# A change to a kernel

A Trainium2 kernel in raw Bass for eight cores. Each change is traced through the code before it is run; then its result is given, and at the end why.

## The inputs

From the reference program:

~~~python
kernel_name = 'mk_sandwich_d1_jaxref_1024_4b3356'
def setup_inputs(seed: int = 0):
    np.random.seed(seed)
    _w = jnp.asarray
    def _L0_attn_setup():
        import jax, jax.numpy as jnp
        import numpy as np
        B, S, D = (4, 2048, 1024)
        key = jax.random.key(seed)
        ks = jax.random.split(key, 7)
        s = 1.0 / np.sqrt(D)
        return {'x': jax.random.normal(ks[0], (B, S, D), dtype=jnp.float32), 'Wq': jax.random.normal(ks[1], (D, D), dtype=jnp.float32) * s, 'bq': jnp.zeros((D,), dtype=jnp.float32), 'Wk': jax.random.normal(ks[2], (D, D), dtype=jnp.float32) * s, 'bk': jnp.zeros((D,), dtype=jnp.float32), 'Wv': jax.random.normal(ks[3], (D, D), dtype=jnp.float32) * s, 'bv': jnp.zeros((D,), dtype=jnp.float32)}
    _L0_attn_in = _L0_attn_setup()
    def _L0_ffn_setup():
        import jax, jax.numpy as jnp
        import numpy as np
        from jax import lax
        DIM = 1024
        N_EXPERTS = 16
        TOPK = 4
        N_GROUPS = 4
        TOPK_GROUPS = 2
        ROUTE_SCALE = 1.0
        INTER = 512
        SHARED_INTER = 2 * INTER
        def _gate(x, gate_w):
            T = x.shape[0]
            logits = x @ gate_w.T
            scores = jax.nn.softmax(logits.astype(jnp.float32), axis=-1)
            original_scores = scores
            g = scores.reshape(T, N_GROUPS, N_EXPERTS // N_GROUPS)
            group_scores = g.max(axis=-1)
            _, gidx = lax.top_k(group_scores, TOPK_GROUPS)
            gmask = jnp.zeros_like(group_scores).at[jnp.arange(T)[:, None], gidx].set(1.0)
            masked = (g * gmask[..., None]).reshape(T, N_EXPERTS)
            _, indices = lax.top_k(masked, TOPK)
            weights = jnp.take_along_axis(original_scores, indices, axis=1)
            weights = weights * ROUTE_SCALE
            return (weights.astype(x.dtype), indices)
        key = jax.random.key(seed)
        ks = jax.random.split(key, 8)
        s = lambda fan_in: 1.0 / np.sqrt(fan_in)
        return {'x': jax.random.normal(ks[0], (2, 1024, DIM), dtype=jnp.float32), 'gate_w': jax.random.normal(ks[1], (N_EXPERTS, DIM), dtype=jnp.float32) * s(DIM), 'w1': jax.random.normal(ks[2], (N_EXPERTS, DIM, INTER), dtype=jnp.float32) * s(DIM), 'w2': jax.random.normal(ks[3], (N_EXPERTS, INTER, DIM), dtype=jnp.float32) * s(INTER), 'w3': jax.random.normal(ks[4], (N_EXPERTS, DIM, INTER), dtype=jnp.float32) * s(DIM), 'ws1': jax.random.normal(ks[5], (DIM, SHARED_INTER), dtype=jnp.float32) * s(DIM), 'ws2': jax.random.normal(ks[6], (SHARED_INTER, DIM), dtype=jnp.float32) * s(SHARED_INTER), 'ws3': jax.random.normal(ks[7], (DIM, SHARED_INTER), dtype=jnp.float32) * s(DIM)}
    _L0_ffn_in = _L0_ffn_setup()
    _d = {
        "L0_attn_x": _L0_attn_in["x"],
        "L0_attn_Wq": _L0_attn_in["Wq"],
        "L0_attn_bq": _L0_attn_in["bq"],
        "L0_attn_Wk": _L0_attn_in["Wk"],
        "L0_attn_bk": _L0_attn_in["bk"],
        "L0_attn_Wv": _L0_attn_in["Wv"],
        "L0_attn_bv": _L0_attn_in["bv"],
        "L0_ffn_gate_w": _L0_ffn_in["gate_w"],
        "L0_ffn_w1": _L0_ffn_in["w1"],
        "L0_ffn_w2": _L0_ffn_in["w2"],
        "L0_ffn_w3": _L0_ffn_in["w3"],
        "L0_ffn_ws1": _L0_ffn_in["ws1"],
        "L0_ffn_ws2": _L0_ffn_in["ws2"],
        "L0_ffn_ws3": _L0_ffn_in["ws3"],
    }
    _x0 = _d["L0_attn_x"]
    _d["L0_attn_x"] = jax.random.normal(jax.random.fold_in(jax.random.key(seed), 1), (16, 2048, 1024), dtype=_x0.dtype)
    del _x0
    return _d
~~~

## The kernel

This version passes the check below. Parts that the changes do not touch are left out, as marked.

~~~python
import numpy as np
import contextlib
import concourse.bass as bass
import concourse.mybir as mybir
from concourse.bass_utils import run_bass_kernel_spmd
F32 = mybir.dt.float32
BF16 = mybir.dt.bfloat16
F16 = mybir.dt.float16
I32 = mybir.dt.int32
U32 = mybir.dt.uint32
AF = mybir.ActivationFunctionType
ALU = mybir.AluOpType
AX = mybir.AxisListType
P = 128
D = 1024
DS = D // P
INTER = 512
NEXP = 16
TOPK = 4
EPS = 1e-5
NCORES = 8
NB = 2
S = 2048
TT = S // P
NT = NB * TT
NTOK = NB * S
CH = 512
NCH = S // CH
ISQ = 1.0 / 32.0
FAR = 4096
XC = D + 2 * NEXP
RS = 6
RT = (NTOK * TOPK - 256) // 256 + NEXP
NI = 2 * RT
NBLK = NTOK // 256
NA = 6
UNITS = [("A", k) for k in range(NA)] + [("R", i) for i in range(RT)] + [("B", k) for k in range(NA, NBLK)]
NU = len(UNITS)
FIRST_B = NA + RT
HALVES = [1 if kind == "R" else 2 for kind, _ in UNITS]
H0 = [sum(HALVES[:n]) for n in range(NU)]
PAIRS = []
for _n in range(FIRST_B, NU + 1):
    if _n > FIRST_B:
        PAIRS.append((_n, UNITS[_n - 1][1], "B"))
    if _n - FIRST_B < NA:
        PAIRS.append((_n, _n - FIRST_B, "A"))
COMB = [2 * blk + q for _, blk, _ in PAIRS for q in range(2)]
def roots_at(p):
    turn, _, kind = PAIRS[p]
    return (turn, 2) if kind == "B" else (turn + 1, 1)
def norm_at(p):
    return roots_at(p + 1) if p + 1 < len(PAIRS) else (NU, 3)
class Chain:
    def __init__(self, eng, sem):
        self.eng = eng
        self.sem = sem
        self.n = 0
    def after(self, instruction):
        instruction.then_inc(self.sem, 1)
        self.n += 1
        self.eng.wait_ge(self.sem, self.n)
def y_bank(n, q, dh):
    c = 4 * n + 2 * q + dh
    return 5 + c % 2 if n < NA else 4 + c % 3
def y_before(n, q, dh):
    for c in range(4 * n + 2 * q + dh - 1, -1, -1):
        m, r = divmod(c, 4)
        if y_bank(m, r // 2, r % 2) == y_bank(n, q, dh):
            return m, r // 2, r % 2
    return None
def build():
    nc = bass.Bass("TRN2", target_bir_lowering=False, dynamic_dma_scratch_size=8192)
    x_in = nc.dram_tensor("x", [NTOK, D], F32, kind="ExternalInput").ap()
    Wq = nc.dram_tensor("Wq", [D, D], F32, kind="ExternalInput").ap()
    Wk = nc.dram_tensor("Wk", [D, D], F32, kind="ExternalInput").ap()
    Wv = nc.dram_tensor("Wv", [D, D], F32, kind="ExternalInput").ap()
    bqd = nc.dram_tensor("bq", [DS, P], F32, kind="ExternalInput").ap()
    bkd = nc.dram_tensor("bk", [DS, P], F32, kind="ExternalInput").ap()
    bvd = nc.dram_tensor("bv", [1, D], F32, kind="ExternalInput").ap()
    gate_w = nc.dram_tensor("gate_w", [NEXP, D], F32, kind="ExternalInput").ap()
    w1 = nc.dram_tensor("w1", [NEXP, D, INTER], F32, kind="ExternalInput").ap()
    w2 = nc.dram_tensor("w2", [NEXP, INTER, D], F32, kind="ExternalInput").ap()
    w3 = nc.dram_tensor("w3", [NEXP, D, INTER], F32, kind="ExternalInput").ap()
    ws1 = nc.dram_tensor("ws1", [D, 2 * INTER], F32, kind="ExternalInput").ap()
    ws2 = nc.dram_tensor("ws2", [2 * INTER, D], F32, kind="ExternalInput").ap()
    ws3 = nc.dram_tensor("ws3", [D, 2 * INTER], F32, kind="ExternalInput").ap()
    out_t = nc.dram_tensor("out", [NTOK, D], F32, kind="ExternalOutput").ap()
    x1d = nc.dram_tensor("x1d", [NTOK, D], F32, kind="Internal").ap()
    xn2d = nc.dram_tensor("xn2d", [NTOK, XC // 2], F32, kind="Internal").ap()
    zd = nc.dram_tensor("zd", [NTOK, D], F32, kind="Internal").ap()
    wb1 = nc.dram_tensor("wb1", [NEXP * P, 4096], BF16, kind="Internal").ap()
    wb3 = nc.dram_tensor("wb3", [NEXP * P, 4096], BF16, kind="Internal").ap()
    wb2 = nc.dram_tensor("wb2", [NEXP * P, 4096], BF16, kind="Internal").ap()
    with contextlib.ExitStack() as ctx:
        ent = ctx.enter_context
        def sb(name, cols, dt):
            return ent(nc.sbuf_tensor(name, [P, cols], dt))
# ... lines 99 to 113 left out
        EK = sb("EK", NT * TOPK, F32)
        bvr = sb("bvr", D, F32)
        urep = sb("urep", D, BF16)
        XNB = sb("XNB", 2048, BF16)
        XS = sb("XS", 2048, F32)
        RA = sb("RA", 16384, F32)
        RV = sb("RV", 16384, BF16)
        RG = sb("RG", 8192, F32)
        RX = sb("RX", 16384, BF16)
        RM = sb("RM", 8192, BF16)
        RT_ = sb("RT", 8192, BF16)
        PS = ent(nc.psum_tensor("PS", [P, 4096], F32))
        def sem(name):
            return ent(nc.semaphore(name))
        def ring(name, n):
            return [sem(f"{name}{i}") for i in range(n)]
# ... lines 130 to 141 left out
        v_lmax, v_ek, v_mm, v_p1, v_pos, v_I, v_idx = [sem("v_" + n) for n in ("lmax", "ek", "mm", "p1", "pos", "I", "idx")]
        v_mul, v_y, v_z, v_w, v_stc, v_mc = [sem("v_" + n) for n in ("mul", "y", "z", "w", "stc", "mc")]
        s_setup, s_wvT, s_sd1, s_xnT, s_u, s_M, s_G, s_exp = [sem("s_" + n) for n in ("setup", "wvT", "sd1", "xnT", "u", "M", "G", "exp")]
        s_sda, s_sdb, s_xn2, s_xfT, s_lg, s_lexp = [sem("s_" + n) for n in ("sda", "sdb", "xn2", "xfT", "lg", "lexp")]
# ... lines 146 to 180 left out
        smask = RVf[:, 3328:3840]
        cmp79 = RVf[:, 3840:3840 + RT * NEXP]
        o_ = 3840 + RT * NEXP
        posf = RVf[:, o_:o_ + 128]
        pdf = RVf[:, o_ + 128:o_ + 256]
# ... lines 186 to 191 left out
        one_e = RVf[:, o_ + 576:o_ + 592]
        wif = RVf[:, o_ + 672:o_ + 672 + RT]
        lof = RVf[:, o_ + 752:o_ + 752 + NI]
        los = RVf[:, o_ + 912:o_ + 912 + NI]
# ... lines 196 to 209 left out
        lidx = XNBf[:, 704:704 + NI].bitcast(I32)
        widx = XNBf[:, 864:864 + RT].bitcast(I32)
        SW1, SW3, SW2 = RX[:, 0:8192], RX[:, 8192:16384], RM
        W1, W3, W2 = RAb[:, 0:4096], RAb[:, 4096:8192], RAb[:, 8192:12288]
        silu = [RA[:, 6144 + i * 1024:6144 + (i + 1) * 1024] for i in range(2)]
        ab = [RAb[:, 16384 + i * 2048:16384 + (i + 1) * 2048] for i in range(2)]
        Y = [RA[:, 10240 + i * 1024:10240 + (i + 1) * 1024] for i in range(4)]
        Xg = [RT_[:, i * 2 * XC:(i + 1) * 2 * XC] for i in range(3)]
        XT = [XS[:].bitcast(BF16)[:, i * 2048:(i + 1) * 2048] for i in range(2)]
        oh = gtmp[:, 0:RT * NEXP]
        wsl = gtmp[:, RT * NEXP:RT * NEXP + NI]
        eti = gtmp[:, RT * NEXP + 160:RT * NEXP + 160 + RT]
        picked = [gtmp[:, RT * NEXP + 240 + i * NEXP:RT * NEXP + 240 + (i + 1) * NEXP] for i in range(4)]
        acc = [RG[:, i * 1024:(i + 1) * 1024] for i in range(8)]
        x1l = [RVf[:, i * 1024:(i + 1) * 1024] for i in range(8)]
        def chance(n, h):
            return Xg[n % 3][:, h * XC + D:(h + 1) * XC].bitcast(F32)
        def bank(i, w=1):
            return PS[:, i * 512:(i + w) * 512]
        def bankb(i):
            return PS[:, i * 512:(i + 1) * 512].bitcast(BF16)
        def rows(t, i, n=P):
            return t[i * n:(i + 1) * n, :]
        def blocks(ap, a):
            return ap.rearrange("p (a t) -> p a t", a=a)
        def col(ap, i):
            return ap[:, i:i + 1]
        def mean(s):
            return lnm[:, 4 * s:4 * s + 1]
        def var(s):
            return lnm[:, 4 * s + 1:4 * s + 2]
        def rstd(s):
            return lnm[:, 4 * s + 2:4 * s + 3]
        def mrstd(s):
            return lnm[:, 4 * s + 3:4 * s + 4]
        def xnb(gti):
            if gti < TT:
                return xnb0[:, gti * D:(gti + 1) * D]
            return XNB[:, (gti % 2) * D:(gti % 2 + 1) * D]
        def xs(gti):
            if gti < TT:
                return XS0[:, (gti % 4) * D:(gti % 4 + 1) * D]
            return XS[:, (gti % 2) * D:(gti % 2 + 1) * D]
        def xs_landed(eng, gti):
            if gti < TT:
                eng.wait_ge(d_x0[gti % 4], 16 * (gti // 4 + 1))
            else:
                eng.wait_ge(d_x1[gti % 2], 16 * ((gti - TT) // 2 + 1))
        def y_evicted(eng, n, q, dh):
# ... lines 259 to 265 left out
            else:
                eng.wait_ge(v_z, 4 * (n - FIRST_B) + 2 * q + dh + 1)
        def xg_landed(eng, n):
            routed = UNITS[n][0] == "R"
            turns = [m for m in range(n % 3, n + 1, 3) if (UNITS[m][0] == "R") == routed]
            eng.wait_ge((d_xg if routed else d_xs)[n % 3], 32 * len(turns))
        def y_free(eng, m):
            j = m - 2 * NA
            if j >= 4:
                eng.wait_ge(d_add[j % 4], 16 * (j // 4))
            elif m >= 4:
                eng.wait_ge(d_y[m % 4], 16 * (m // 4))
        def front_stored(eng):
            for k in range(4):
                eng.wait_ge(d_y[k], 16 * len(range(k, 2 * NA, 4)))
            eng.wait_ge(d_zero, 16 * (NT - 2 * NA))
        def all_added(eng):
            for k in range(4):
                eng.wait_ge(d_add[k], 16 * len(range(k, NI, 4)))
        @block.sync
        def _(q):
# ... lines 287 to 298 left out
            def load_residual(i):
                q.dma_start(out=xr[i % 4], in_=rows(x_in, i)).then_inc(d_xr[i % 4], 16)
            def store_xn2(i):
                q.wait_ge(g_xb, i + 1)
                q.dma_start(out=rows(xn2d, i)[:, 0:D // 2], in_=xn2b[i % 2].bitcast(F32)).then_inc(d_xns[i % 2], 16)
            def store_chances(b):
                q.wait_ge(v_ek, b + 1)
                q.dma_start(out=xn2d[b * S:(b + 1) * S, D // 2:XC // 2].rearrange("(t p) c -> p t c", p=P),
                            in_=Sc[:, b * 256:(b + 1) * 256].rearrange("p (t c) -> p t c", t=TT)
                            ).then_inc(d_pb, 16)
# ... lines 309 to 336 left out
            def load_rows(n):
                q.wait_ge(t_x, 2 * (n - 3) + 2)
                for k in range(2):
                    q.wait_ge(d_xns[k], 16 * (NT // 2))
                for h in range(2):
                    q.dma_start(out=Xg[n % 3][:, h * XC:h * XC + D].bitcast(F32),
                                in_=rows(xn2d, 2 * UNITS[n][1] + h)[:, 0:D // 2]).then_inc(d_xs[n % 3], 16)
            def store_y(n):
                for h in range(2):
                    m = 2 * n + h
                    q.wait_ge(s_y, 4 * n + 2 * h + 2)
                    q.dma_start(out=rows(zd, m), in_=Y[m % 4]).then_inc(d_y[m % 4], 16)
            def load_x1(c):
                q.dma_start(out=x1l[c % 8], in_=rows(x1d, COMB[c])).then_inc(d_x1l[c % 8], 16)
            def load_sum(c):
                q.dma_start(out=acc[c % 8], in_=rows(zd, COMB[c])).then_inc(d_z[c % 8], 16)
# ... lines 353 to 366 left out
            for c in range(8):
                load_x1(c)
            loaded = FIRST_B
            while loaded < FIRST_B + 3:
                load_rows(loaded)
                loaded += 1
# ... lines 373 to 384 left out
                    if c >= 3 and c + 5 < NT:
                        q.wait_ge(d_out[(c - 3) % 8], 16 * ((c - 3) // 8 + 1))
                        load_x1(c + 5)
            for i in range(8):
                q.wait_ge(d_out[i], 16 * NT // 8)
        @block.gpsimd
        def _(g):
            own = Chain(g, g_own)
            last_w, last_x = g.to_reg(NEXP * P - 1), g.to_reg(NTOK - 1)
            for W, dst, landed in ((Wq, Wq_b, d_wq), (Wk, Wk_b, d_wk), (Wv, Wv_b, d_wv)):
                for h in range(2):
                    g.dma_start(out=blocks(dst, DS)[:, 4 * h:4 * h + 4, :],
                                in_=W[512 * h:512 * h + 512, :].rearrange("(a p) d -> p a d", p=P)).then_inc(landed, 16)
            g.memset(identb[:], 0.0)
            g.memset(identf[:], 0.0)
            g.memset(epsc[:], EPS)
            own.after(g.iota(smx[:, 0:16].bitcast(I32), pattern=[[1, 16]], base=0, channel_multiplier=0))
            own.after(g.tensor_copy(iota16[:], smx[:, 0:16].bitcast(I32)))
            own.after(g.iota(smx[:, 0:1].bitcast(I32), pattern=[[1, 1]], base=0, channel_multiplier=1))
            g.tensor_copy(pcol[:], smx[:, 0:1].bitcast(I32))
            g.affine_select(out=identb[:], in_=identb[:], compare_op=ALU.not_equal,
                            fill=1.0, base=0, pattern=[[-1, P]], channel_multiplier=1)
            g.affine_select(out=identf[:], in_=identf[:], compare_op=ALU.not_equal,
                            fill=1.0, base=0, pattern=[[-1, P]], channel_multiplier=1).then_inc(g_const, 1)
            def convert(k):
                e, piece = divmod(k, 3)
                if k >= 4:
                    g.wait_ge(d_cast[k % 4], 16 * (k // 4))
                src, dst, na = ((w1, wb1, 8), (w3, wb3, 8), (w2, wb2, 4))[piece]
                g.dma_start(out=rows(dst, e).rearrange("p (a i) -> p a i", a=na),
                            in_=src[e].rearrange("(a p) i -> p a i", p=P)).then_inc(d_cast[k % 4], 16)
            turns = iter(range(3 * NEXP))
            def convert_next(ready, value):
                g.wait_ge(ready, value)
                convert(next(turns))
            for j in (10, 13, 16):
                convert_next(t_V, j)
            for b in range(NB):
                if b == 1:
                    for j in (1, 4, 7, 10, 13):
                        convert_next(t_V, TT + j)
                for j in (1, 6, 11, 16, 21, 26):
                    convert_next(t_G, b * NCH * DS + j)
                for j in (1, 2, 4, 5, 7, 8, 10, 11, 13, 14, 15):
                    convert_next(t_sc, b * TT + j)
                if b == 1:
                    g.wait_ge(v_n1, NT)
                    g.memset(Lt, 1.0)
                    g.memset(onesb, 1.0)
                    own.after(g.iota(iotai, pattern=[[1, NI]], base=0, channel_multiplier=0))
                    g.tensor_copy(iota158, iotai)
                    own.after(g.tensor_copy(iotah, iotai))
                    g.iota(iotai[:, 0:TT], pattern=[[P, TT]], base=1, channel_multiplier=1)
                    own.after(g.iota(iotai[:, TT:NT], pattern=[[-P, TT]], base=-1, channel_multiplier=-1))
                    g.tensor_copy(tv, iotai[:, 0:NT])
                    g.affine_select(out=Lt, in_=Lt, compare_op=ALU.is_gt, fill=0.0, base=0,
                                    pattern=[[1, P]], channel_multiplier=-1).then_inc(g_late, 1)
                    g.wait_ge(t_sc, NT)
                    g.wait_ge(t_G, 2 * NCH * DS)
                    for W, dst, na in ((ws1, SW1, 8), (ws3, SW3, 8), (ws2, SW2, 8)):
                        for h in range(2):
                            g.dma_start(out=blocks(dst[:, 0:8192], na)[:, 4 * h:4 * h + 4, :],
                                        in_=W[512 * h:512 * h + 512, :].rearrange("(a p) d -> p a d", p=P)
                                        ).then_inc(d_sw, 16)
                for kb in range(TT):
                    i = b * TT + kb
                    g.wait_ge(s_xn2, i + 1)
                    if i >= 2:
                        g.wait_ge(d_xns[kb % 2], 16 * (i // 2))
                    g.tensor_copy(xn2b[kb % 2], tb[kb % 2]).then_inc(g_xb, 1)
                    if b == 0 and kb in (1, 4, 7, 10, 13, 15):
                        convert(next(turns))
            assert next(turns, None) is None
            for k in range(2):
                g.wait_ge(d_xns[k], 16 * (NT // 2))
            g.memset(zeros, 0.0).then_inc(g_zero, 1)
            def load_w(dst, src, i, landed):
                g.indirect_dma_start(out=dst, out_offset=None, in_=src,
                                     in_offset=bass.IndirectOffsetOnAxis(ap=col(widx, i), axis=0),
                                     bounds_check=last_w, oob_is_err=False).then_inc(landed, 16)
            def gather_x(n):
                i = UNITS[n][1]
                g.wait_ge(t_x, 2 * (n - 3) + 2)
                if i >= 3:
                    g.wait_ge(v_w, i - 1)
                for h in range(2):
                    g.indirect_dma_start(out=Xg[n % 3][:, h * XC:(h + 1) * XC].bitcast(F32), out_offset=None, in_=xn2d,
                                         in_offset=bass.IndirectOffsetOnAxis(ap=col(lidx, 2 * i + h), axis=0),
                                         bounds_check=last_x, oob_is_err=False).then_inc(d_xg[n % 3], 16)
            g.wait_ge(v_idx, 1)
            for k in range(4):
                g.wait_ge(d_cast[k], 16 * 3 * NEXP // 4)
            g.wait_ge(d_pb, 32)
            g.wait_ge(t_av, NT)
            def add_y(i, h):
                m = 2 * (NA + i) + h
                g.wait_ge(s_y, 4 * NA + 2 * i + h + 1)
                g.wait_ge(v_y, 2 * i + h + 1)
                j = 2 * i + h
                if j == 0:
                    front_stored(g)
                elif h == 0:
                    g.wait_ge(d_add[(j - 2) % 4], 16 * ((j - 2) // 4 + 1))
                    g.wait_ge(d_add[(j - 1) % 4], 16 * ((j - 1) // 4 + 1))
                g.indirect_dma_start(out=zd, out_offset=bass.IndirectOffsetOnAxis(ap=col(lidx, 2 * i + h), axis=0),
                                     in_=Y[m % 4], in_offset=None, bounds_check=last_x, oob_is_err=False,
                                     compute_op=ALU.add).then_inc(d_add[j % 4], 16)
            gather_x(NA)
            load_w(W1, wb1, 0, d_w1)
            gather_x(NA + 1)
            load_w(W3, wb3, 0, d_w3)
            load_w(W2, wb2, 0, d_w2)
            gather_x(NA + 2)
            g.wait_ge(t_h1, 2 * (H0[NA] + 1))
            load_w(W1, wb1, 1, d_w1)
            for i in range(RT):
                n = NA + i
                if i >= 1:
                    g.wait_ge(t_y, 4 * n)
                    load_w(W2, wb2, i, d_w2)
                if i + 1 < RT:
                    g.wait_ge(t_h3, 2 * (H0[n] + 1))
                    load_w(W3, wb3, i + 1, d_w3)
                if i >= 1:
                    add_y(i - 1, 0)
                    add_y(i - 1, 1)
                if i + 2 < RT:
                    g.wait_ge(t_h1, 2 * (H0[n + 1] + 1))
                    load_w(W1, wb1, i + 2, d_w1)
                if i + 3 < RT:
                    gather_x(n + 3)
            add_y(RT - 1, 0)
            add_y(RT - 1, 1)
            for c in range(NT):
                g.wait_ge(s_nrm, c + 1)
                g.wait_ge(d_x1l[c % 8], 16 * (c // 8 + 1))
                g.tensor_tensor(out=x1l[c % 8], in0=acc[c % 8], in1=x1l[c % 8], op=ALU.add).then_inc(g_o, 1)
        @block.tensor
        def _(t):
            t.wait_ge(d_small, 64)
            t.wait_ge(g_const, 1)
            t.transpose(bank(7)[:, 0:8], RA[0:DS, 12288:12288 + P], identf[0:DS, 0:DS])
            t.transpose(bank(7)[:, 8:16], RA[0:DS, 13312:13312 + P], identf[0:DS, 0:DS])
            for j in range(DS):
                ins = t.transpose(bank(7)[:, 16 + j * 16:32 + j * 16], RA[0:NEXP, 14336 + j * P:14336 + (j + 1) * P],
                                  identf[0:NEXP, 0:NEXP])
            ins.then_inc(t_setup, 1)
            def rows_T(gti):
                t.wait_ge(v_n1, gti + 1)
                if gti < TT:
                    if gti < 2:
                        t.wait_ge(s_wvT, 7 + gti)
                    else:
                        t.wait_ge(s_xnT, gti - 1)
                else:
                    t.wait_ge(s_xnT, gti)
                pb = 6 + gti % 2 if gti < TT else 7
                for a in range(DS):
                    ins = t.transpose(bankb(pb)[:, a * P:(a + 1) * P], xnb(gti)[:, a * P:(a + 1) * P], identb[:])
                ins.then_inc(t_T, 1)
            def values(gti):
                tile = gti % TT
                t.wait_ge(s_xnT, gti + 1)
                if gti == 0:
                    t.wait_ge(s_wvT, DS)
                if gti >= 2:
                    t.wait_ge(v_V, gti - 1)
                if tile < 2 and gti >= TT:
                    t.wait_ge(v_x1, gti - 1)
                for eh in range(2):
                    for dt in range(DS):
                        ins = t.matmul(bank(2 * (gti % 2) + eh), xnT[:, dt * S + tile * P:dt * S + (tile + 1) * P],
                                       WvT[:, dt * D + eh * 512:dt * D + (eh + 1) * 512],
                                       start=(dt == 0), stop=(dt == DS - 1))
                ins.then_inc(t_V, 1)
            def project(b):
                for cc in range(NCH):
                    for j in range(DS):
                        k = (b * NCH + cc) * DS + j
                        if k >= 2:
                            t.wait_ge(s_G, k - 1)
                        if k < 2:
                            t.wait_ge(s_M, 16)
                            t.wait_ge(s_xnT, TT)
                        if b == 1 and cc == 0 and j < 2:
                            t.wait_ge(s_xfT, TT)
                        for dt in range(DS):
                            ins = t.matmul(bank(4 + k % 2), M[:, dt * D + j * P:dt * D + (j + 1) * P],
                                           xnT[:, dt * S + cc * CH:dt * S + (cc + 1) * CH],
                                           start=(dt == 0), stop=(dt == DS - 1))
                        ins.then_inc(t_G, 1)
            def scores(b):
                for qb in range(TT):
                    i = b * TT + qb
                    if qb == 0:
                        t.wait_ge(s_G, (b + 1) * NCH * DS)
                        t.wait_ge(v_V, (b + 1) * TT)
                    if qb >= 2:
                        t.wait_ge(s_exp, i - 1)
                    if b == 1 and qb == 1:
                        t.wait_ge(s_lg, TT)
                    for kc in range(4):
                        for dt in range(DS):
                            ins = t.matmul(bank(4 * (qb % 2) + kc), GT[:, dt * S + qb * P:dt * S + (qb + 1) * P],
                                           xnT[:, dt * S + kc * CH:dt * S + (kc + 1) * CH],
                                           start=(dt == 0), stop=(dt == DS - 1))
                    ins.then_inc(t_sc, 1)
            def attend(b, kb):
                i = b * TT + kb
                if kb == 0:
                    t.wait_ge(s_exp, (b + 1) * TT - 1)
                if kb >= 2:
                    t.wait_ge(v_x1, i - 1)
                for qc in range(TT):
                    if kb == 0:
                        t.wait_ge(v_vs, b * TT + qc + 1)
                    for dh in range(2):
                        ins = t.matmul(bank(2 * (kb % 2) + dh), Ab[:, qc * S + kb * P:qc * S + (kb + 1) * P],
                                       V[:, qc * D + dh * 512:qc * D + (dh + 1) * 512],
                                       start=(qc == 0), stop=(qc == TT - 1))
                ins.then_inc(t_av, 1)
            def gate_T(i):
                t.wait_ge(s_xn2, i + 1)
                if i >= 1:
                    t.wait_ge(s_xfT, i)
                for a in range(DS):
                    ins = t.transpose(bank(4 + a // 4)[:, (a % 4) * P:(a % 4 + 1) * P],
                                      tb[i % 2][:, a * P:(a + 1) * P], identf[:])
                ins.then_inc(t_gt, 1)
            def gate_mm(i):
                t.wait_ge(s_xfT, i + 1)
                if i >= 1:
                    t.wait_ge(s_lg, i)
                for a in range(DS):
                    ins = t.matmul(bank(6)[:, 0:NEXP], xfT[:, a * P:(a + 1) * P],
                                   gwT[:, a * NEXP:(a + 1) * NEXP], start=(a == 0), stop=(a == DS - 1))
                ins.then_inc(t_gm, 1)
            def attend_all(b):
                for kb in range(TT):
                    i = b * TT + kb
                    attend(b, kb)
                    if b == 0 and kb >= 1:
                        rows_T(TT + kb - 1)
                    if kb >= 2:
                        gate_T(i - 2)
                    if kb >= 3:
# ... lines 631 to 701 left out
            def hidden(n, hf, first):
# ... lines 703 to 710 left out
                W = (W1 if first else W3) if kind == "R" else (SW1 if first else SW3)
# ... lines 712 to 726 left out
            def down(n):
# ... lines 728 to 731 left out
                W = W2 if kind == "R" else SW2
# ... lines 733 to 747 left out
            def slots(tt):
                t.wait_ge(v_I, tt + 1)
                for k in range(4):
                    ins = t.matmul(bank(4)[:, 0:NI], Jb[tt % RS][:, k * P:(k + 1) * P],
                                   I2[tt % RS][:, k * NI:(k + 1) * NI],
                                   start=(tt == 0 and k == 0), stop=(tt == NT - 1 and k == 3))
                ins.then_inc(t_oh, 1)
            def slot_run(first, count):
                for tt in range(first, first + count):
                    slots(tt)
# ... lines 758 to 803 left out
        def _(s):
# ... lines 805 to 807 left out
            def sd(slot, ready, done, n=1):
                s.wait_ge(*ready)
                if n == 1:
                    s.activation(rstd(slot), var(slot), AF.Sqrt, bias=col(epsc, 0)).then_inc(done, 1)
                else:
                    v4 = lnm[:, 4 * slot:4 * (slot + n)].rearrange("p (s c) -> p s c", c=4)
                    s.activation(v4[:, :, 2:3], v4[:, :, 1:2], AF.Sqrt, bias=col(epsc, 0)).then_inc(done, 1)
            def take_xnT(gti):
                tile = gti % TT
                s.wait_ge(t_T, gti + 1)
                pb = 6 + gti % 2 if gti < TT else 7
                s.copy(blocks(xnT[:], DS)[:, :, tile * P:(tile + 1) * P], blocks(bankb(pb), DS)).then_inc(s_xnT, 1)
# ... lines 820 to 835 left out
            def soft(b):
                for qb in range(TT):
                    i = b * TT + qb
                    s.wait_ge(v_nb, i + 1)
                    if b == 0 and qb == 0:
                        s.wait_ge(t_M, 16)
                    s.activation(Ab[:, qb * S:(qb + 1) * S], bank(4 * (qb % 2), 4), AF.Exp,
                                 bias=col(smx, 8 + i % 2), scale=ISQ, accum_out=col(smx, 4 + i % 2)).then_inc(s_exp, 1)
            def take_xfT(i):
                s.wait_ge(t_gt, i + 1)
                if i >= 1:
                    s.wait_ge(t_gm, i)
                s.copy(xfT[:, 0:512], bank(4))
                s.copy(xfT[:, 512:1024], bank(5)).then_inc(s_xfT, 1)
            def take_logits(i):
                s.wait_ge(t_gm, i + 1)
                s.copy(Sc[:, i * NEXP:(i + 1) * NEXP], bank(6)[:, 0:NEXP]).then_inc(s_lg, 1)
            def normalize(i):
                sd(4 + i % 2, (v_stb, i + 1), s_sdb)
                s.wait_ge(v_mb, i + 1)
                if i >= 2:
                    s.wait_ge(t_gt, i - 1)
                    s.wait_ge(g_xb, i - 1)
                s.activation(tb[i % 2], xr[i % 4], AF.Identity, bias=mrstd(4 + i % 2),
                             scale=rstd(4 + i % 2)).then_inc(s_xn2, 1)
# ... lines 861 to 908 left out
            def take_XT(n, q):
                s.wait_ge(t_x, 2 * n + q + 1)
                if n >= 2:
                    s.wait_ge(t_h3, 2 * (H0[n - 2] + HALVES[n - 2]))
                s.copy(blocks(XT[n % 2], DS)[:, :, q * P:(q + 1) * P], blocks(bankb(7), DS)).then_inc(s_xT, 1)
            def silus(n, hf):
                hh = H0[n] + hf
                for j in range(2):
                    s.wait_ge(t_h1, 2 * hh + j + 1)
                    if hh >= 2:
                        s.wait_ge(v_mul, 2 * (hh - 2) + j + 1)
                    s.activation(silu[hh % 2][:, j * 512:(j + 1) * 512], bank(j), AF.Silu).then_inc(s_silu, 1)
            def take_y(n):
                kind, i = UNITS[n]
                for q in range(2):
                    m = 2 * n + q
                    for dh in range(2 if kind == "A" else 1):
                        s.wait_ge(t_y, 4 * n + 2 * q + dh + 1)
                        y_free(s, m)
                        if kind == "A":
                            s.copy(Y[m % 4][:, dh * 512:(dh + 1) * 512], bank(y_bank(n, q, dh))).then_inc(s_y, 1)
                        else:
                            s.wait_ge(v_w, i + 2)
                            s.activation(Y[m % 4][:, 0:512], bank(y_bank(n, q, 0)), AF.Copy,
                                         scale=col(wsl, 2 * i + q)).then_inc(s_y, 1)
# ... lines 934 to 946 left out
            for n in range(NU):
# ... lines 948 to 950 left out
                if n == 0:
                    take_xfT(30)
                    take_logits(29)
                if 1 <= n <= FIRST_B:
                    take_y(n - 1)
                combined(n, 1)
# ... lines 957 to 974 left out
        def _(v):
            own = Chain(v, v_own)
            def stats(slot, src, done):
                v.bn_stats(lnb[:, 12 * slot:12 * slot + 6], src[:, 0:512])
                own.after(v.bn_stats(lnb[:, 12 * slot + 6:12 * slot + 12], src[:, 512:1024]))
                v.bn_aggr(lnm[:, 4 * slot:4 * slot + 2], lnb[:, 12 * slot:12 * slot + 12]).then_inc(done, 1)
            def inverse(slot, ready):
                v.wait_ge(*ready)
                own.after(v.reciprocal(rstd(slot), rstd(slot)))
                return v.tensor_scalar(out=mrstd(slot), in0=mean(slot), scalar1=rstd(slot), scalar2=-1.0,
                                       op0=ALU.mult, op1=ALU.mult)
            def stats1(gti):
                xs_landed(v, gti)
                stats(gti % 2, xs(gti), v_st1)
            def norm1(gti):
                own.after(inverse(gti % 2, (s_sd1, gti + 1)))
                if gti >= TT + 2:
                    v.wait_ge(t_T, gti - 1)
                v.tensor_scalar(out=xnb(gti), in0=xs(gti), scalar1=rstd(gti % 2), scalar2=mrstd(gti % 2),
                                op0=ALU.mult, op1=ALU.add).then_inc(v_n1, 1)
            def key_share(gti):
                v.wait_ge(v_n1, gti + 1)
                if gti >= 1:
                    v.wait_ge(v_r, gti)
                out = junk if gti < TT else xs(gti).bitcast(BF16)[:, 0:D]
                v.scalar_tensor_tensor(out=out, in0=xnb(gti), scalar=1.0, in1=urep[:], op0=ALU.mult, op1=ALU.mult,
                                       accum_out=col(rq, gti)).then_inc(v_r, 1)
            def take_V(gti):
                tile = gti % TT
                v.wait_ge(t_V, gti + 1)
                if gti == 0:
                    v.wait_ge(d_small, 64)
                v.tensor_tensor(out=V[:, tile * D:(tile + 1) * D], in0=bank(2 * (gti % 2), 2), in1=bvr[:],
                                op=ALU.add).then_inc(v_V, 1)
            def peak(i):
                nm, t1, nb = col(smx, i % 2), col(smx, 2 + i % 2), col(smx, 8 + i % 2)
                v.wait_ge(t_sc, i + 1)
                own.after(v.reduce_max(nm, bank(4 * (i % 2), 4), axis=AX.X, negate=True))
                own.after(v.tensor_tensor(out=t1, in0=nm, in1=col(rq, i), op=ALU.subtract))
                v.tensor_scalar(out=nb, in0=t1, scalar1=col(rq, i), scalar2=ISQ, op0=ALU.add, op1=ALU.mult).then_inc(v_nb, 1)
            def scale_V(i):
                tile = i % TT
                v.wait_ge(s_exp, i + 1)
                own.after(v.reciprocal(col(smx, 6 + i % 2), col(smx, 4 + i % 2)))
                v.tensor_scalar(out=V[:, tile * D:(tile + 1) * D], in0=V[:, tile * D:(tile + 1) * D],
                                scalar1=col(smx, 6 + i % 2), scalar2=None, op0=ALU.mult).then_inc(v_vs, 1)
            def soft(b):
                for qb in range(TT):
                    peak(b * TT + qb)
                    if qb >= 1:
                        scale_V(b * TT + qb - 1)
                scale_V(b * TT + TT - 1)
# ... lines 1027 to 1077 left out
                own.after(v.tensor_copy(gi2, gi8.rearrange("p (k c) -> p k c", c=8)[:, :, 0:2]))
                i4 = iota16[:, 0:4].rearrange("p (o g) -> p o g", o=1).to_broadcast([P, TT, 4])
                for c, dst in enumerate((gsel, gs2)):
                    ins = v.tensor_tensor(out=dst.rearrange("p (k g) -> p k g", g=4), in0=i4,
                                          in1=gi2[:, :, c:c + 1].to_broadcast([P, TT, 4]), op=ALU.is_equal)
                own.after(ins)
                own.after(v.tensor_tensor(out=gsel, in0=gsel, in1=gs2, op=ALU.add))
                own.after(v.tensor_tensor(out=msk.rearrange("p (k c) -> p k c", c=4), in0=sc.rearrange("p (k c) -> p k c", c=4),
                                          in1=gsel.rearrange("p (k o) -> p k o", o=1).to_broadcast([P, 4 * TT, 4]),
                                          op=ALU.mult))
                for k in range(TT):
                    ins = v.max(out=mv8[:, 8 * k:8 * k + 8], in_=msk[:, 16 * k:16 * k + 16])
                own.after(ins)
                for k in range(TT):
                    ins = v.max_index(out=mi8[:, 8 * k:8 * k + 8], in_max=mv8[:, 8 * k:8 * k + 8],
                                      in_values=msk[:, 16 * k:16 * k + 16])
                own.after(ins)
                v.tensor_copy(EK[:, b * 64:(b + 1) * 64].rearrange("p (k c) -> p k c", c=4),
                              mi8.rearrange("p (k c) -> p k c", c=8)[:, :, 0:4]).then_inc(v_ek, 1)
            e_t = "p (e t) -> p e t"
            def members():
                v.wait_ge(v_ek, 2)
                ek = EK[:].rearrange("p (t k) -> p k t", k=4)
                for k in range(4):
                    ins = v.tensor_tensor(out=eq[k].rearrange(e_t, e=NEXP),
                                          in0=iota16[:].rearrange("p (e o) -> p e o", o=1).to_broadcast([P, NEXP, NT]),
                                          in1=ek[:, k:k + 1, :].to_broadcast([P, NEXP, NT]), op=ALU.is_equal)
                own.after(ins)
                v.tensor_tensor(out=Mm, in0=eq[0], in1=eq[1], op=ALU.add)
                own.after(v.tensor_tensor(out=ptmp.bitcast(BF16)[:, 0:512], in0=eq[2], in1=eq[3], op=ALU.add))
                v.tensor_tensor(out=Mm, in0=Mm, in1=ptmp.bitcast(BF16)[:, 0:512], op=ALU.add).then_inc(v_mm, 1)
                v.memset(smask, 1.0)
                own.after(v.memset(one_e, 1.0))
                v.memset(smask.rearrange(e_t, e=NEXP)[:, :, 0:1], 0.0)
            def places():
                v.wait_ge(t_p1, 1)
                v.tensor_copy(P1, bank(4)).then_inc(v_p1, 1)
                v.wait_ge(t_tot, 1)
                own.after(v.tensor_tensor_scan(out=Cs, data0=smask, data1=bank(4), initial=0.0, op0=ALU.mult, op1=ALU.add))
                own.after(v.tensor_copy(n_e, Cs.rearrange(e_t, e=NEXP)[:, :, NT - 1:NT].rearrange("p e o -> p (e o)")))
                own.after(v.tensor_tensor(out=Cs, in0=Cs, in1=bank(4), op=ALU.subtract))
                own.after(v.tensor_tensor(out=pos, in0=P1, in1=Cs, op=ALU.add))
                v.tensor_scalar(out=st_e, in0=iota16[:], scalar1=256.0, scalar2=None, op0=ALU.mult)
                own.after(v.tensor_scalar(out=n_e, in0=n_e, scalar1=1.0, scalar2=None, op0=ALU.mult))
                c16 = cmp79[:, 0:256].rearrange("p (e j) -> p e j", j=16)
                own.after(v.tensor_tensor(out=c16, in0=n_e.rearrange("p (e o) -> p e o", o=1).to_broadcast([P, 16, 16]),
                                          in1=st_e.rearrange("p (o j) -> p o j", o=1).to_broadcast([P, 16, 16]),
                                          op=ALU.is_gt))
                own.after(v.tensor_reduce(out=t_e, in_=c16, axis=AX.X, op=ALU.add))
                own.after(v.tensor_tensor_scan(out=end_e, data0=one_e, data1=t_e, initial=0.0, op0=ALU.mult, op1=ALU.add))
                own.after(v.tensor_tensor(out=st_e, in0=end_e, in1=t_e, op=ALU.subtract))
                own.after(v.tensor_scalar(out=st_e, in0=st_e, scalar1=256.0, scalar2=None, op0=ALU.mult))
                own.after(v.tensor_tensor(out=pos.rearrange(e_t, e=NEXP), in0=pos.rearrange(e_t, e=NEXP),
                                          in1=st_e.rearrange("p (e o) -> p e o", o=1).to_broadcast([P, NEXP, NT]),
                                          op=ALU.add))
                pf = posf.rearrange("p (t k) -> p k t", k=4)
                for k in range(4):
                    own.after(v.tensor_tensor(out=ptmp, in0=eq[k], in1=pos, op=ALU.mult))
                    own.after(v.tensor_reduce(out=pf[:, k:k + 1, :].rearrange("p o t -> p (o t)"),
                                              in_=ptmp.rearrange("p (e t) -> p t e", e=NEXP), axis=AX.X, op=ALU.add))
                own.after(v.tensor_copy(posi, posf))
                own.after(v.tensor_scalar(out=pdi, in0=posi, scalar1=7, scalar2=None, op0=ALU.logical_shift_right))
                own.after(v.tensor_copy(pdf, pdi))
                own.after(v.tensor_scalar(out=pdi, in0=posi, scalar1=127, scalar2=None, op0=ALU.bitwise_and))
                v.tensor_copy(pmf, pdi).then_inc(v_pos, 1)
                v.wait_ge(v_pos, 1)
            def owners():
                c79 = cmp79.rearrange("p (i e) -> p i e", e=NEXP)
                own.after(v.tensor_tensor(out=c79, in0=end_e.rearrange("p (o e) -> p o e", o=1).to_broadcast([P, RT, NEXP]),
                                          in1=iota158[:, 0:RT].rearrange("p (i o) -> p i o", o=1).to_broadcast([P, RT, NEXP]),
                                          op=ALU.is_le))
                own.after(v.tensor_reduce(out=eti, in_=c79, axis=AX.X, op=ALU.add))
                own.after(v.tensor_scalar(out=eti, in0=eti, scalar1=float(NEXP - 1), scalar2=None, op0=ALU.min))
                v.memset(wif[:, 0:1], 0.0)
                own.after(v.tensor_tensor(out=wif[:, 1:RT], in0=eti[:, 1:RT], in1=eti[:, 0:RT - 1], op=ALU.is_equal))
                own.after(v.tensor_scalar(out=wif, in0=wif, scalar1=float(FAR), scalar2=col(pcol, 0), op0=ALU.mult, op1=ALU.add))
                own.after(v.scalar_tensor_tensor(out=wif, in0=eti, scalar=float(P), in1=wif, op0=ALU.mult, op1=ALU.add))
                own.after(v.tensor_copy(widx, wif))
            def slots(tt):
                if tt == 0:
                    v.wait_ge(t_gm, NT)
                    for k in range(4):
                        v.wait_ge(d_x1s[k], 16 * (NT // 4))
                    for k in range(2):
                        v.wait_ge(d_xns[k], 16 * (NT // 2))
                if tt >= RS:
                    v.wait_ge(t_oh, tt - RS + 1)
                for k in range(4):
                    c = 4 * tt + k
                    v.tensor_scalar(out=Jb[tt % RS][:, k * P:(k + 1) * P], in0=iotah[:, 0:P], scalar1=col(pmf, c),
                                    scalar2=None, op0=ALU.is_equal)
                    ins = v.tensor_scalar(out=I2[tt % RS][:, k * NI:(k + 1) * NI], in0=iotah, scalar1=col(pdf, c),
                                          scalar2=col(tv, tt), op0=ALU.is_equal, op1=ALU.mult)
                ins.then_inc(v_I, 1)
            def slot_run(first, count):
                for tt in range(first, first + count):
                    slots(tt)
            def lists():
                found = bank(4)[:, 0:NI]
                v.wait_ge(t_oh, NT)
                own.after(v.tensor_copy(lof, found))
                v.tensor_scalar(out=los, in0=lof, scalar1=0.0, scalar2=float(S), op0=ALU.is_lt, op1=ALU.mult)
                own.after(v.tensor_scalar(out=loz, in0=lof, scalar1=0.0, scalar2=float(2 * FAR), op0=ALU.is_equal, op1=ALU.mult))
                own.after(v.scalar_tensor_tensor(out=los, in0=los, scalar=-1.0, in1=loz, op0=ALU.add, op1=ALU.add))
                own.after(v.scalar_tensor_tensor(out=lof, in0=lof, scalar=-1.0, in1=lof, op0=ALU.mult, op1=ALU.max))
                own.after(v.tensor_tensor(out=los, in0=los, in1=lof, op=ALU.add))
                v.tensor_copy(lidx, los).then_inc(v_idx, 1)
            def chosen():
                v.tensor_tensor(out=oh.rearrange("p (i e) -> p i e", e=NEXP),
                                in0=eti.rearrange("p (i o) -> p i o", o=1).to_broadcast([P, RT, NEXP]),
                                in1=iota16[:].rearrange("p (o e) -> p o e", o=1).to_broadcast([P, RT, NEXP]),
                                op=ALU.is_equal).then_inc(v_w, 1)
                v.wait_ge(v_w, 1)
            def pick(i):
                xg_landed(v, NA + i)
                for h in range(2):
                    ins = v.scalar_tensor_tensor(out=picked[(2 * i + h) % 4], in0=chance(NA + i, h), scalar=1.0,
                                                 in1=oh[:, i * NEXP:(i + 1) * NEXP], op0=ALU.mult, op1=ALU.mult,
                                                 accum_out=col(wsl, 2 * i + h))
                ins.then_inc(v_w, 1)
            def muls(n, hf):
                hh = H0[n] + hf
                for j in range(2):
                    v.wait_ge(t_h3, 2 * hh + j + 1)
                    v.wait_ge(s_silu, 2 * hh + j + 1)
                    if n >= 2:
                        v.wait_ge(t_y, 4 * (n - 1))
                    v.tensor_tensor(out=ab[n % 2][:, hf * 1024 + j * 512:hf * 1024 + (j + 1) * 512],
                                    in0=silu[hh % 2][:, j * 512:(j + 1) * 512], in1=bank(2 + j), op=ALU.mult).then_inc(v_mul, 1)
            def take_y(n):
                for q in range(2):
                    m = 2 * n + q
                    v.wait_ge(t_y, 4 * n + 2 * q + 2)
                    y_free(v, m)
                    v.wait_ge(v_w, n - NA + 2)
                    v.tensor_scalar(out=Y[m % 4][:, 512:1024], in0=bank(y_bank(n, q, 1)), scalar1=col(wsl, m - 2 * NA),
                                    scalar2=None, op0=ALU.mult).then_inc(v_y, 1)
            def combine_first(c, n):
                a = acc[c % 8]
                v.wait_ge(d_z[c % 8], 16 * (c // 8 + 1))
                if UNITS[n][0] == "B":
                    for dh in range(2):
                        hs = slice(dh * 512, (dh + 1) * 512)
                        v.wait_ge(t_y, 4 * n + 2 * (c % 2) + dh + 1)
                        v.tensor_tensor(out=a[:, hs], in0=a[:, hs], in1=bank(y_bank(n, c % 2, dh)),
                                        op=ALU.add).then_inc(v_z, 1)
            def combine_rest(c, n):
                if UNITS[n][0] == "B":
                    v.wait_ge(v_z, 4 * (n - FIRST_B) + 2 * (c % 2) + 2)
                if c >= 4:
                    v.wait_ge(s_nrm, c - 3)
                stats(6 + c % 4, acc[c % 8], v_stc)
            def combine_inverse(pair):
                for h in range(2):
                    c = 2 * pair + h
                    own.after(inverse(6 + c % 4, (s_sdc, pair + 1)))
                    v.tensor_tensor(out=mrstd(6 + c % 4), in0=mrstd(6 + c % 4), in1=col(nma, COMB[c]),
                                    op=ALU.subtract).then_inc(v_mc, 1)
            v.wait_ge(s_setup, 1)
            b3 = bq3[:].rearrange("p (a c) -> p a c", c=3)
            bqc = bqk[:, 0:8].rearrange("p (a c) -> p a c", c=1)
            v.wait_ge(g_const, 1)
            left = smx[:, 0:8].rearrange("p (a c) -> p a c", c=1)
            own.after(v.tensor_copy(b3[:, :, 0:1], bqc))
            own.after(v.tensor_tensor(out=left, in0=bqc, in1=b3[:, :, 0:1], op=ALU.subtract))
            own.after(v.tensor_copy(b3[:, :, 1:2], left))
            own.after(v.tensor_tensor(out=left, in0=left, in1=b3[:, :, 1:2], op=ALU.subtract))
            v.tensor_copy(b3[:, :, 2:3], left)
            v.tensor_copy(bkb.rearrange("p (a j) -> p a j", a=DS),
                          bqk[:, 8:16].rearrange("p (a c) -> p a c", c=1).to_broadcast([P, DS, P])).then_inc(v_bq, 1)
            stats1(0)
            stats1(1)
            for gti in range(TT):
                norm1(gti)
                if gti + 2 < TT:
                    stats1(gti + 2)
                if gti >= 8:
                    take_V(gti - 8)
            for gti in range(TT - 8, TT):
                take_V(gti)
            v.wait_ge(s_u, 1)
            for gti in range(TT):
                key_share(gti)
            v.wait_ge(t_b, 1)
            v.tensor_reduce(out=bG[:], in_=bank(6)[:, 0:24].rearrange("p (j c) -> p j c", c=3), axis=AX.X,
                            op=ALU.add).then_inc(v_bG, 1)
            soft(0)
            residuals(0)
            for gti in range(TT, NT):
                take_V(gti)
            choose(0)
            soft(1)
            residuals(1)
            for n in range(NA):
                muls(n, 0)
                if n == 1:
                    members()
                if n == 2:
                    owners()
                    slot_run(0, 4)
                if n == 3:
                    slot_run(12, 8)
                if n == 4:
                    slot_run(28, 4)
                    lists()
                    chosen()
                muls(n, 1)
                if n == 0:
                    choose(1)
                if n == 1:
                    places()
                if n in (2, 3):
                    slot_run(16 * n - 28, 8)
            for n in range(NA, FIRST_B):
                pick(n - NA)
                if n > NA:
                    take_y(n - 1)
                muls(n, 0)
            take_y(FIRST_B - 1)
            for n in range(FIRST_B, NU + 1):
                for p, (turn, _, kind) in enumerate(PAIRS):
                    if turn == n and kind == "B":
                        combine_first(2 * p, n - 1)
                        combine_first(2 * p + 1, n - 1)
                if n < NU:
                    muls(n, 0)
                for p, (turn, blk, kind) in enumerate(PAIRS):
                    if turn == n and kind == "B":
                        combine_rest(2 * p, n - 1)
                        combine_rest(2 * p + 1, n - 1)
                        combine_inverse(p - 1)
                if n < NU:
                    muls(n, 1)
                for p, (turn, blk, kind) in enumerate(PAIRS):
                    if turn == n and kind == "A":
                        for c in (2 * p, 2 * p + 1):
                            combine_first(c, blk)
                            combine_rest(c, blk)
                        if p >= 1:
                            combine_inverse(p - 1)
            combine_inverse(len(PAIRS) - 1)
    return nc
def kernel(**inputs):
    x = np.ascontiguousarray(inputs["L0_attn_x"])
    per_core = [
        {
            "x": x[2 * c:2 * c + 2].reshape(NTOK, D),
            "Wq": inputs["L0_attn_Wq"], "Wk": inputs["L0_attn_Wk"],
            "Wv": inputs["L0_attn_Wv"],
            "bq": np.asarray(inputs["L0_attn_bq"]).reshape(DS, P),
            "bk": np.asarray(inputs["L0_attn_bk"]).reshape(DS, P),
            "bv": np.asarray(inputs["L0_attn_bv"]).reshape(1, D),
            "gate_w": inputs["L0_ffn_gate_w"],
            "w1": inputs["L0_ffn_w1"], "w2": inputs["L0_ffn_w2"],
            "w3": inputs["L0_ffn_w3"],
            "ws1": inputs["L0_ffn_ws1"], "ws2": inputs["L0_ffn_ws2"],
            "ws3": inputs["L0_ffn_ws3"],
        }
        for c in range(NCORES)
    ]
    nc = build()
    res = run_bass_kernel_spmd(nc, per_core, core_ids=list(range(NCORES)))
    out = np.concatenate([r["out"].reshape(2, S, D) for r in res.results], axis=0)
    return np.ascontiguousarray(out.astype(np.float32))
~~~

## The check

Each version is built for the chip and then run in the instruction-level simulator with its race detector on. The run must end, and the outputs must be finite and agree with the reference within bounds. A version can fail by a data race, a semaphore race, a deadlock, NaN or inf, wrong values, a read of memory that it has not written, or a refusal by the build. The simulator fills memory that was never written with NaN and refuses most reads of bytes that still belong to an earlier tile.

## Change 1, to the kernel above

~~~diff
--- before.py
+++ after.py
@@ -497,22 +497,23 @@
             gather_x(NA + 2)
             g.wait_ge(t_h1, 2 * (H0[NA] + 1))
             load_w(W1, wb1, 1, d_w1)
+            gather_x(NA + 3)
             for i in range(RT):
                 n = NA + i
                 if i >= 1:
                     g.wait_ge(t_y, 4 * n)
                     load_w(W2, wb2, i, d_w2)
+                    add_y(i - 1, 0)
                 if i + 1 < RT:
                     g.wait_ge(t_h3, 2 * (H0[n] + 1))
                     load_w(W3, wb3, i + 1, d_w3)
                 if i >= 1:
-                    add_y(i - 1, 0)
                     add_y(i - 1, 1)
                 if i + 2 < RT:
                     g.wait_ge(t_h1, 2 * (H0[n + 1] + 1))
                     load_w(W1, wb1, i + 2, d_w1)
-                if i + 3 < RT:
-                    gather_x(n + 3)
+                if i + 4 < RT:
+                    gather_x(n + 4)
             add_y(RT - 1, 0)
             add_y(RT - 1, 1)
             for c in range(NT):
@@ -1190,6 +1191,7 @@
                 v.wait_ge(v_w, 1)
             def pick(i):
                 xg_landed(v, NA + i)
+                v.wait_ge(v_w, i + 1)
                 for h in range(2):
                     ins = v.scalar_tensor_tensor(out=picked[(2 * i + h) % 4], in0=chance(NA + i, h), scalar=1.0,
                                                  in1=oh[:, i * NEXP:(i + 1) * NEXP], op0=ALU.mult, op1=ALU.mult,
@@ -1288,8 +1290,10 @@
                     places()
                 if n in (2, 3):
                     slot_run(16 * n - 28, 8)
+            pick(0)
             for n in range(NA, FIRST_B):
-                pick(n - NA)
+                if n + 1 < FIRST_B:
+                    pick(n + 1 - NA)
                 if n > NA:
                     take_y(n - 1)
                 muls(n, 0)
~~~

### Trace

1. The diff, hunk by hunk.
 - Before the routed loop, `gather_x(NA + 3)` is added on gpsimd. It touches Xg slot 0, `d_xg[0]`, `t_x` and `v_w`.
 - In the loop, `add_y(i - 1, 0)` moves ahead of the W3 load. It touches zd, `d_add`, `s_y` and `v_y`.
 - The in-loop gather becomes `gather_x(n + 4)` under `i + 4 < RT`.
 - `pick` gains `v.wait_ge(v_w, i + 1)`.
 - On vector, `pick(0)` comes before the loop and `pick(n + 1 - NA)` runs one unit ahead.

2. Coverage: RT = (16384-256)//256 + 16 = 63 + 16 = 79. Units NA..NA+3 (6..9) are gathered before the loop. The loop gathers routed indices 4 (i=0) through 78 (i=74). Each is gathered once, so the `d_xg` totals are unchanged. Picks cover 0, then 1..78 for n = 6..83; n = 84 skips. Each index is again covered once.

3. Does the earlier gather overwrite rows still being read? `gather_x(9)` writes slot 0, which held unit 6. It waits `t_x` >= 14, so both transposes of unit 6 are done. It also waits `v_w` >= 2: `chosen` gives 1 and pick(0) gives 2. Middle trip i=40 (n=46): `gather_x(50)` writes slot 2, last used by unit 47. It waits `t_x` >= 96, which covers unit 47, and `v_w` >= 43, which pick(41) brings. Last, i=74: unit 84 follows unit 81, with `v_w` >= 77 from pick(75). Both readers are closed by `gather_x`'s own waits, which follow the unit number rather than the call site.

4. Can `d_xg` be met by the wrong increments? The next use of a slot's semaphore is issued only after PE's `t_x` and vector's `v_w` show that the older 32-step was consumed. For unit 6, `turns` is [6], so the wait is 32; for unit 9 it is 64. No two turns are in flight on one semaphore. Two gathers of one turn share it, but the full 32 is awaited.

5. Vector's early picks: pick(1) waits `v_w` >= 2, which pick(0) alone supplies. pick(i) writes `picked[(2 * i + h) % 4]`, reused two picks later, and the new wait proves pick(i-1) complete. `wsl` columns 2i and 2i+1 differ from those read by the earlier unit's `take_y`. `oh` was closed in `chosen` by `v.wait_ge(v_w, 1)`. The `take_y` waits of `v_w` >= i+2 still name pick(i), since increments come in order from vector.

6. Could the look-ahead pick wait for a gather that gpsimd cannot issue? At vector trip n, pick(i+1) needs gather n+1, issued at gpsimd trip i-3 or before the loop. That trip needs pick(i-2), done three vector trips earlier, plus `t_x` and `t_h1` of unit n-2. In the other direction, `gather_x(n + 4)` needs pick(i+1), the first action of vector trip n. For i >= 1, `add_y(i-1)` had already waited for vector's `take_y(n-1)`, which now stands after that pick. For i=0, pick(1) needs gather 7, issued long before. `t_x` of n+1 precedes the `t_h1` of n+1 awaited just above. No cycle there.

7. Could the moved add wait on W3(i+1)? `add_y(i-1, 0)` needs scalar and vector to evict unit n-1's first half. `t_y` >= 4n just passed, so the down products exist. Vector needs pick(i+1), `v_w`, and `y_free`, whose `d_add` wait names adds of routed unit i-3, issued two trips earlier. Scalar's printed pieces need at most SiLU of unit n and XT copies whose `t_h3` wait is two units back; those use W1 and W3 loaded earlier. The exact order in scalar's loop and PE's `hidden`/`down` is partly left out, and nothing printed links them to W3(i+1).

8. At i=1 the add has j=0 and calls `front_stored`. Unit 6's eviction already waits `d_y` through `y_free`; the zero stores follow `g_zero`, set before the routed loads. The issuing lines for those stores are left out.

9. Do adds to zd become unordered? For h=0, `add_y` still waits both `d_add` completions of unit i-2. Halves 0 and 1 of one unit remain in flight together, as two lists of one expert with distinct tokens. The Trainium skill warns that overlapping accumulates lose data and asks for the earlier semaphore; the h=0 waits keep that between units. Y[m%4] reuse still goes by `d_add`.

10. The sync queue's `load_rows` for B units writes columns 0..D of each half after `t_x` of unit n-3. The chance columns read by pick lie beyond D, so an earlier pick loses nothing.

11. Weighing: no printed line yields a race, a miscount or a cycle. The riskiest access is the gather of unit n+4 over slot (n+1)%3, closed by `t_x` and `v_w` >= i-1 in `gather_x`. The remaining doubt is a deadlock through unseen scalar or PE ordering. The forecast is a pass.

Verdict before the run: it passes the check (chance of passing: 88 in 100).

### Result

The version passed the check. It also gave the right result on a Trainium2 chip.

## Why change 1 passed

A near version failed with a data race:

~~~text
RaceCondition: Single-core race (core 0)
WRITE(RA) without proper synchronization with prior op WRITE(RA) which is DVE instruction #1262, but this WRITE is only synchronized with DVE instructions through #1261.
Prior Instruction I-24202 : DVE TensorScalarPtr out=[dt.float32@RA_set+15840:[[16384, 128], [1, 16]], dt.float32@RA_set+15600:[[16384, 128], [1, 1]]] in=[dt.float32@RT_set+512:[[4096, 128], [1, 16]], 1, dt.float32@RA_set+14336:[[16384, 128], [1, 16]]] op0=AluOpType.mult reverse0=False op1=AluOpType.mult reverse1=False apply_transpose=False is_tensor_scalar_addr=False is_scalar_tensor_tensor=True is_tensor_tensor_scan=False negate_second_output=False 
[cut]
~~~

From that version to this one:

~~~diff
--- before.py
+++ after.py
@@ -1192,4 +1192,5 @@
             def pick(i):
                 xg_landed(v, NA + i)
+                v.wait_ge(v_w, i + 1)
                 for h in range(2):
                     ins = v.scalar_tensor_tensor(out=picked[(2 * i + h) % 4], in0=chance(NA + i, h), scalar=1.0,
~~~

The easiest place to break was the scratch tile `picked[(2 * i + h) % 4]`, which pick(i) and pick(i-2) share. In the kernel before the change, `take_y(n - 1)` stood between picks. Its `v.wait_ge(v_w, n - NA + 2)` had proved pick(i-2) complete before pick(i) wrote.

With picks one unit ahead, the last `take_y` before pick(i) waits only for `v_w` >= i-1, which is pick(i-3). Before pick(2) no `take_y` of a routed unit has run at all. `gather_x(NA + 2)` carries no `v_w` wait either, because its wait starts at `i >= 3`. The added `v.wait_ge(v_w, i + 1)` closes this: `chosen` gives 1 and each pick gives 1, so it proves pick(i-1) complete.

The near version lacks only that line. Its message names the prior write at RA 15840, which is `picked[0]`: 14336 + 79*16 + 240. Its accumulator column is 15600, `wsl` column 0, so the writer is pick(0), half 0. The later write is likely pick(2), half 0; the message does not print it.

The rule comes from the message: a later DVE write of the same bytes must be synchronized with the earlier one, even on one engine. No printed line reads `picked`, and the Trainium skill's VectorE reference calls that queue in-order, so harm on a chip is unlikely (the near version there: not run).

The trace in hindsight. The forecast was right. Step 5 decided it: it saw `picked` reused two picks later and closed it with "the new wait proves pick(i-1) complete". It did not work out that, with the picks moved one unit ahead of an unmoved `take_y`, the `take_y` waits leave only pick(i-3) proved, so it did not show why the line is needed. Step 11 ranked the Xg gather as riskiest, while the near version failed on `picked`.

Steps 7 and 8 rested on left-out scalar, PE and store lines. The passing run settles the deadlock doubt for that run: the moved add and the earlier gathers completed in the simulator, and separately the version gave the right result on a chip.

To carry over. When a VectorE step is moved one trip ahead of the eviction whose wait also ordered reuse of its rotating scratch, recount which earlier write the remaining waits prove complete. Include scratch outputs that nothing reads, since the checker demands order there too.
